# A change to a kernel

A Trainium2 kernel in Tile for eight cores. Each change is traced through the code before it is run; then its result is given, and at the end why.

## The reference

~~~python
import numpy as np
import jax
import jax.numpy as jnp
def _softmax(x, axis=-1):
    return jax.nn.softmax(x, axis=axis)
def _gelu(x):
    return jax.nn.gelu(x, approximate=True)
def _silu(x):
    return jax.nn.silu(x)
def _sigmoid(x):
    return jax.nn.sigmoid(x)
def _layernorm(x, axis=-1, eps=1e-05):
    m = jnp.mean(x, axis=axis, keepdims=True)
    v = jnp.var(x, axis=axis, keepdims=True)
    return (x - m) / jnp.sqrt(v + eps)
def _scatter_add(tgt, idx, src, axis=0):
    return tgt.at[idx].add(src)
def _segment_sum(src, seg, n):
    return jax.ops.segment_sum(src, seg, n)
kernel_name = 'mk_seq_postln_d1_jaxref_r8_d1ba2f'
def setup_float32(seed: int=0):
    np.random.seed(seed)
    _w = jnp.asarray
    def _L0_attn_setup():
        import jax, jax.numpy as jnp
        import numpy as np
        HIDDEN = 512
        NUM_HEADS = 32
        HEAD_DIM = HIDDEN // NUM_HEADS
        def _fp8_roundtrip(x):
            return x.astype(jnp.float8_e4m3fn).astype(jnp.float32)
        key = jax.random.key(0)
        ks = jax.random.split(key, 10)
        B, S = (2, 512)
        hidden_states = jax.random.normal(ks[0], (B, S, HIDDEN), dtype=jnp.float32)
        scale = 0.02
        def lin(kw, kb):
            w = jax.random.normal(kw, (HIDDEN, HIDDEN), dtype=jnp.float32) * scale
            b = jax.random.normal(kb, (HIDDEN,), dtype=jnp.float32) * scale
            return (w, b)
        wq, bq = lin(ks[1], ks[2])
        wk, bk = lin(ks[3], ks[4])
        wv, bv = lin(ks[5], ks[6])
        wl, bl = lin(ks[7], ks[8])
        wq, bq = (_fp8_roundtrip(wq), _fp8_roundtrip(bq))
        wk, bk = (_fp8_roundtrip(wk), _fp8_roundtrip(bk))
        wv, bv = (_fp8_roundtrip(wv), _fp8_roundtrip(bv))
        return {'hidden_states': hidden_states, 'wq': wq, 'bq': bq, 'wk': wk, 'bk': bk, 'wv': wv, 'bv': bv, 'wl': wl, 'bl': bl}
    _L0_attn_in = _L0_attn_setup()
    def _L0_ffn_setup():
        import jax, jax.numpy as jnp
        import numpy as np
        import math
        B, S, IN, OUT = (4, 256, 512, 512)
        E, R, K = (8, 64, 128)
        SCALE = 64.0 / 64.0
        MULTIPLIER = 1.0
        key = jax.random.key(0)
        ks = jax.random.split(key, 6)
        return {'x': jax.random.normal(ks[0], (B, S, IN), jnp.float32), 'W_org': jax.random.normal(ks[1], (OUT, IN), jnp.float32) * 0.02, 'lora_down': jax.random.normal(ks[2], (E, IN, R), jnp.float32) * 0.02, 'lora_up': jax.random.normal(ks[3], (E, R, OUT), jnp.float32) * 0.02, 'lora_keys': jax.random.normal(ks[4], (E, K), jnp.float32), 'Wq': jax.random.normal(ks[5], (K, IN), jnp.float32) * 0.02}
    _L0_ffn_in = _L0_ffn_setup()
    _d = {'L0_attn_hidden_states': _L0_attn_in['hidden_states'], 'L0_attn_wq': _L0_attn_in['wq'], 'L0_attn_bq': _L0_attn_in['bq'], 'L0_attn_wk': _L0_attn_in['wk'], 'L0_attn_bk': _L0_attn_in['bk'], 'L0_attn_wv': _L0_attn_in['wv'], 'L0_attn_bv': _L0_attn_in['bv'], 'L0_attn_wl': _L0_attn_in['wl'], 'L0_attn_bl': _L0_attn_in['bl'], 'L0_ffn_W_org': _L0_ffn_in['W_org'], 'L0_ffn_lora_down': _L0_ffn_in['lora_down'], 'L0_ffn_lora_up': _L0_ffn_in['lora_up'], 'L0_ffn_lora_keys': _L0_ffn_in['lora_keys'], 'L0_ffn_Wq': _L0_ffn_in['Wq']}
    _x0 = _d['L0_attn_hidden_states']
    _d['L0_attn_hidden_states'] = jax.random.normal(jax.random.fold_in(jax.random.key(0), 1), (4, 256, 512), dtype=_x0.dtype)
    del _x0
    return _d
def reference_float32(L0_attn_hidden_states, L0_attn_wq, L0_attn_bq, L0_attn_wk, L0_attn_bk, L0_attn_wv, L0_attn_bv, L0_attn_wl, L0_attn_bl, L0_ffn_W_org, L0_ffn_lora_down, L0_ffn_lora_up, L0_ffn_lora_keys, L0_ffn_Wq):
    def _L0_attn_ref(hidden_states, wq, bq, wk, bk, wv, bv, wl, bl):
        import jax, jax.numpy as jnp
        import numpy as np
        HIDDEN = 512
        NUM_HEADS = 32
        HEAD_DIM = HIDDEN // NUM_HEADS
        def _fp8_roundtrip(x):
            return x.astype(jnp.float8_e4m3fn).astype(jnp.float32)
        B, S, E = hidden_states.shape
        H, D = (NUM_HEADS, HEAD_DIM)
        q = (hidden_states @ wq.T + bq).reshape(B, S, H, D)
        k = (hidden_states @ wk.T + bk).reshape(B, S, H, D)
        v = (hidden_states @ wv.T + bv).reshape(B, S, H, D)
        latent = hidden_states @ wl.T + bl
        scores = jnp.einsum('bshd,bstd->bsht', q, k) / np.sqrt(D).astype(np.float32)
        probs = jax.nn.softmax(scores, axis=-1)
        context = jnp.einsum('bsht,bstd->bshd', probs, v).reshape(B, S, E)
        return context
    def _L0_ffn_ref(x, W_org, lora_down, lora_up, lora_keys, Wq):
        import jax, jax.numpy as jnp
        import numpy as np
        import math
        B, S, IN, OUT = (4, 256, 512, 512)
        E, R, K = (8, 64, 128)
        SCALE = 64.0 / 64.0
        MULTIPLIER = 1.0
        base = jnp.einsum('bsi,oi->bso', x, W_org)
        q = jnp.einsum('bi,ki->bk', x.mean(axis=1), Wq)
        scores = jnp.einsum('bk,ek->be', q, lora_keys) / math.sqrt(K)
        coeffs = jax.nn.softmax(scores, axis=-1)
        h = jnp.einsum('bsi,eir->bser', x, lora_down)
        delta = jnp.einsum('be,bser,ero->bso', coeffs, h, lora_up)
        return base + delta * (SCALE * MULTIPLIER)
    x = L0_attn_hidden_states
    x = _layernorm(x + _L0_attn_ref(x, L0_attn_wq, L0_attn_bq, L0_attn_wk, L0_attn_bk, L0_attn_wv, L0_attn_bv, L0_attn_wl, L0_attn_bl), axis=-1)
    x = _layernorm(x + _L0_ffn_ref(x, L0_ffn_W_org, L0_ffn_lora_down, L0_ffn_lora_up, L0_ffn_lora_keys, L0_ffn_Wq), axis=-1)
    return x
_drawn_inputs = setup_float32
def setup_float32(seed=0):
    import zlib
    import numpy as np
    out = dict(_drawn_inputs(seed))
    spreads = {}
    factors = {'L0_attn_wq': 3.133,
     'L0_attn_bq': 8.0,
     'L0_attn_wk': 2.825,
     'L0_attn_bk': 8.0,
     'L0_attn_bv': 8.0,
     'L0_ffn_lora_keys': 8.0,
     'L0_ffn_Wq': 8.0}
    for name, (base, spread) in spreads.items():
        noise = np.random.default_rng([zlib.crc32(name.encode()), seed]).standard_normal(out[name].shape)
        drawn = base * np.exp(spread * noise) if base else spread * noise
        out[name] = jnp.asarray(drawn.astype(out[name].dtype))
    for name, factor in factors.items():
        out[name] = (out[name] * factor).astype(out[name].dtype)
    return out
def setup_inputs():
    return {k: jnp.asarray(v).astype(jnp.bfloat16) for k, v in setup_float32(0).items()}
def reference(**inputs):
    out = reference_float32(**{k: v.astype(jnp.float32) for k, v in inputs.items()})
    return jax.tree.map(lambda v: v.astype(jnp.bfloat16), out)
~~~

## The kernel

This version passes the check below.

~~~python
from contextlib import ExitStack
import concourse.bass as bass
import concourse.tile as tile
from concourse import mybir
from concourse.libnrt import get_dma_mask_from_physical, logical_to_physical_core_id
from concourse.masks import make_identity
BF = mybir.dt.bfloat16
F32 = mybir.dt.float32
ACT = mybir.ActivationFunctionType
ALU = mybir.AluOpType
AX = mybir.AxisListType
ET = mybir.EngineType
MESH = ("core_a", "core_b")
EPS = 1e-5
def input_shard_spec():
    return {"L0_attn_hidden_states": (MESH, "hbm", None)}
def _route(arm, rank):
    node = arm.logical - arm.logical % 8 + rank
    phys = logical_to_physical_core_id(node)
    return phys % 8, arm.pa.rid, get_dma_mask_from_physical(arm.pa.phys, phys)
def kernel(tc: tile.TileContext, ins: dict, outs: list) -> None:
    nc = tc.nc
    x_d = ins["L0_attn_hidden_states"][:].flatten_outer_dims()
    w_d = [ins["L0_attn_w" + c][:].rearrange("(p c) i -> p c i", c=4) for c in "qkv"]
    wo_d = ins["L0_ffn_W_org"][:]
    down_d = ins["L0_ffn_lora_down"][:]
    up_d = ins["L0_ffn_lora_up"][:]
    keys_d = ins["L0_ffn_lora_keys"][:]
    fq_d = ins["L0_ffn_Wq"][:]
    out_d = outs[0][:].flatten_outer_dims()
    with tc.sbuf_pool(name="sb", bufs=1) as sb, tc.psum_pool(name="ps", bufs=1) as psp:
        keep = [psp.tile([128, 512], F32, name="bank%d" % b) for b in range(4)]
        early = tc.psum_pool(name="early", bufs=1)
        pool = early.__enter__()
        bank = [pool.tile([128, 512], F32, name="early%d" % b) for b in range(4)] + keep
        half = [b[:].bitcast(BF) for b in bank]
        recv = sb.tile([128, 8], F32, name="recv")
        gath = [sb.tile([128, 512], BF, name="gath%d" % r) for r in range(8)]
        mine = sb.tile([128, 512], BF, name="mine")
        coll = tc.collective(
            replica_groups=[list(range(8))],
            shared_outs=[recv[:]] + [g[:] for g in gath[1:]],
            sems=8,
        )
        order = tc.manual_schedule(engines={ET.PE, ET.Activation, ET.DVE, ET.SP})
        with order, ExitStack() as stack:
            x = sb.tile([128, 512], BF, name="x")
            w = [sb.tile([128, 4, 512], BF, name="w%d" % j) for j in range(3)]
            wz = sb.tile([128, 512], BF, name="wz")
            nc.vector.memset(wz[:], 0.0)
            bias = [sb.tile([128, 512], BF, name="bias%d" % j) for j in range(3)]
            for j in range(3):
                nc.vector.memset(bias[j][:], 0.0)
            ones = sb.tile([128, 128], BF, name="ones")
            nc.vector.memset(ones[:], 1.0)
            ident = sb.tile([128, 128], BF, name="ident")
            make_identity(nc, ident[:])
            nc.sync.dma_start(out=x[:], in_=x_d)
            for j, (c, queue) in enumerate(zip("qkv", (nc.sync, nc.sync, nc.gpsimd))):
                queue.dma_start(out=bias[j][0:1, :], in_=ins["L0_attn_b" + c][:].unsqueeze(0))
            fq = sb.tile([128, 512], BF, name="fq")
            keys = sb.tile([8, 128], BF, name="keys")
            wo = sb.tile([128, 4, 512], BF, name="wo")
            down = sb.tile([128, 8, 4, 64], BF, name="down")
            up = sb.tile([128, 4, 512], BF, name="up")
            for j in range(1, 3):
                for hf in range(2):
                    nc.sync.dma_start(
                        out=w[j][:, hf * 2 : hf * 2 + 2], in_=w_d[j][:, hf * 2 : hf * 2 + 2]
                    )
            nc.sync.dma_start(out=wo[:], in_=wo_d.rearrange("(c p) i -> p c i", p=128))
            nc.sync.dma_start(out=fq[:], in_=fq_d)
            nc.sync.dma_start(out=keys[:], in_=keys_d)
            nc.sync.dma_start(
                out=down[:].rearrange("p e c r -> p e (c r)"),
                in_=down_d.rearrange("e (p c) r -> p e (c r)", c=4),
            )
            nc.sync.dma_start(
                out=up[:],
                in_=up_d.rearrange("e r o -> (e r) o").rearrange("(c p) o -> p c o", p=128),
            )
            eps = sb.tile([128, 1], F32, name="eps")
            nc.vector.memset(eps[:], EPS)
            V = sb.tile([128, 32, 17], BF, name="V")
            nc.vector.memset(V[:, :, 16:17], 1.0)
            pmask = sb.tile([128, 2], F32, name="pmask")
            nc.vector.tensor_reduce(
                out=pmask[:],
                in_=ident[:].rearrange("p (a par d) -> p par a d", par=2, d=16),
                axis=AX.XY,
                op=ALU.add,
            )
            cc = stack.enter_context(coll)
            sem_x, sem_g = cc.sems[0], cc.sems
            for hf in range(2):
                nc.scalar.dma_start(
                    out=w[0][:, hf * 2 : hf * 2 + 2], in_=w_d[0][:, hf * 2 : hf * 2 + 2]
                )
            nc.scalar.preload_act_table_set("natural_log_exp_and_others")
            def vcopy(out, in_):
                nc.vector.tensor_copy(out=out, in_=in_)
            def acopy(out, in_):
                nc.scalar.copy(out=out, in_=in_)
            def busy(b, n):
                for _ in range(n):
                    nc.tensor.matmul(
                        bank[b][:], lhsT=wz[:, 0:128], rhs=wz[:], start=True, stop=True
                    )
            PS = {(0, 0): 4, (0, 1): 5, (1, 0): 6, (1, 1): 7, (2, 0): 0, (2, 1): 1}
            TB = {(0, 0): 0, (0, 1): 2, (1, 0): 0, (1, 1): 2, (2, 0): 0, (2, 1): 2}
            ps = {
                key: bank[b][:, 0:256].rearrange("p (c n) -> p c n", c=2) for key, b in PS.items()
            }
            def bias_mm(j, hf, start):
                nc.tensor.matmul(
                    ps[j, hf],
                    lhsT=ident[:, 0:1].to_broadcast([128, 128]),
                    rhs=bias[j][:].rearrange("p (q c) -> p c q", c=4)[:, hf * 2 : hf * 2 + 2],
                    start=start,
                    stop=not start,
                )
            busy(7, 3)
            xT = sb.tile([128, 4, 128], BF, name="xT")
            xTj = sb.tile([128, 4, 128], BF, name="xTj")
            hx = [half[b][:, 0:512].rearrange("p (c n) -> p c n", c=4) for b in range(8)]
            idj = ident[:].rearrange("p (tb j r) -> p j tb r", tb=4, j=4)
            for ic in range(4):
                nc.tensor.transpose(
                    hx[ic // 2][:, ic % 2, :], x[:, ic * 128 : (ic + 1) * 128], ident[:]
                )
            for ic in range(4):
                nc.tensor.transpose(hx[2][:, ic, :], x[:, ic * 128 : (ic + 1) * 128], idj)
            vcopy(xT[:, 0:2], hx[0][:, 0:2])
            acopy(xT[:, 2:4], hx[1][:, 0:2])
            vcopy(xTj[:], hx[2])
            wT = {}
            def trans_w(j, hf):
                for ic in range(4):
                    hb = half[TB[j, hf] + ic // 2].rearrange("p (i k m) -> p i k m", i=4, k=2)
                    for k in range(2):
                        nc.tensor.transpose(
                            hb[:, ic % 2, k, :],
                            w[j][:, hf * 2 + k, ic * 128 : (ic + 1) * 128],
                            ident[:],
                        )
                wT[j, hf] = sb.tile([128, 4, 2, 128], BF, name="wT%d%d" % (j, hf))
            def evac_w(j, hf, part):
                b = TB[j, hf] + part
                (vcopy, acopy)[part](
                    wT[j, hf][:, part * 2 : part * 2 + 2].rearrange("p i k m -> p (i k m)"),
                    half[b][:, 0:512],
                )
            hd = [sb.tile([128, 32, 16], BF, name="hd%d" % j) for j in range(2)]
            tm = {}
            def proj_mm(j, hf, first=False, last=True, ics=range(4)):
                for ic in ics:
                    nc.tensor.matmul(
                        ps[j, hf],
                        lhsT=(xTj if j == 2 else xT)[:, ic, :],
                        rhs=wT[j, hf][:, ic],
                        start=first and ic == 0,
                        stop=last and ic == 3,
                    )
            def proj_tm(j, hf, eng):
                tm[j, hf] = sb.tile([128, 2, 128], BF, name="tm%d%d" % (j, hf))
                eng(tm[j, hf][:], ps[j, hf])
            def proj_hd(j, hf):
                if j < 2:
                    out = hd[j][:, :, hf * 8 : hf * 8 + 8].rearrange("p t (c q) -> p c q t", c=2)
                else:
                    out = V[:, :, 0:16].rearrange("p t (q c) -> p c q t", c=4)
                    out = out[:, hf * 2 : hf * 2 + 2]
                nc.vector.transpose(out=out, in_=tm[j, hf][:].rearrange("p c (h q) -> p c q h", q=4))
            def dT(j, jj, b, k):
                nc.tensor.transpose(
                    hx[b][:, k, :],
                    hd[j][:, jj * 8 : jj * 8 + 8, :].rearrange("p t d -> p (t d)"),
                    ident[:],
                )
            trans_w(0, 0)
            evac_w(0, 0, 0)
            evac_w(0, 0, 1)
            trans_w(0, 1)
            evac_w(0, 1, 0)
            evac_w(0, 1, 1)
            trans_w(1, 0)
            evac_w(1, 0, 0)
            evac_w(1, 0, 1)
            bias_mm(0, 0, True)
            proj_mm(0, 0)
            proj_tm(0, 0, acopy)
            trans_w(1, 1)
            evac_w(1, 1, 0)
            evac_w(1, 1, 1)
            proj_hd(0, 0)
            bias_mm(0, 1, True)
            proj_mm(0, 1)
            proj_tm(0, 1, acopy)
            proj_hd(0, 1)
            bias_mm(1, 0, True)
            proj_mm(1, 0)
            proj_tm(1, 0, acopy)
            proj_hd(1, 0)
            bias_mm(1, 1, True)
            proj_mm(1, 1)
            proj_tm(1, 1, acopy)
            proj_hd(1, 1)
            qs = sb.tile([128, 4, 128], BF, name="qs")
            for jj in range(4):
                dT(0, jj, 4, jj)
            acopy(qs[:], hx[4])
            trans_w(2, 0)
            evac_w(2, 0, 0)
            for jj in range(4):
                dT(1, jj, 5 + jj // 3, jj % 3)
            trans_w(2, 1)
            ks = sb.tile([128, 4, 4, 2, 32], BF, name="ks")
            for e in range(2):
                nc.vector.tensor_scalar(
                    out=ks[:, 0:3, :, e, :],
                    in0=hx[5][:, 0:3].rearrange("p j (tb t) -> p j tb t", tb=4),
                    scalar1=pmask[:, e : e + 1],
                    scalar2=None,
                    op0=ALU.mult,
                )
                nc.scalar.activation(
                    ks[:, 3:4, :, e, :],
                    hx[6][:, 0:1].rearrange("p j (tb t) -> p j tb t", tb=4),
                    ACT.Copy,
                    scale=pmask[:, e : e + 1],
                )
            evac_w(2, 1, 0)
            evac_w(2, 0, 1)
            evac_w(2, 1, 1)
            S = [bank[4 + rg] for rg in range(4)]
            for rg in range(4):
                for j in range(4):
                    for tb in range(4):
                        nc.tensor.matmul(
                            S[rg][tb * 32 : tb * 32 + 32, 0:256].rearrange(
                                "p (e j t) -> p j e t", e=2, j=4
                            )[:, j],
                            lhsT=qs[rg * 32 : rg * 32 + 32, j, tb * 32 : tb * 32 + 32],
                            rhs=ks[rg * 32 : rg * 32 + 32, j, tb],
                            start=j == 0,
                            stop=False,
                            skip_group_check=True,
                        )
            nm = sb.tile([128, 4, 8], BF, name="nm")
            P = [sb.tile([128, 2, 128], BF, name="P%d" % rg) for rg in range(4)]
            PT = sb.tile([128, 4, 2, 128], BF, name="PT")
            def neg_max(rg):
                nc.vector.tensor_reduce(
                    out=nm[:, rg, :],
                    in_=S[rg][:, 0:256].rearrange("p (s t) -> p s t", t=32),
                    axis=AX.X,
                    op=ALU.max,
                    negate=True,
                )
            def sub_max(rg, act=True):
                nc.tensor.matmul(
                    S[rg][:, 0:256],
                    lhsT=ident[:],
                    rhs=nm[:, rg, :].unsqueeze(2).to_broadcast([128, 8, 32]),
                    start=False,
                    stop=True,
                    skip_group_check=True,
                )
                if act:
                    exp_p(rg)
            def exp_p(rg):
                nc.scalar.activation(
                    P[rg][:].rearrange("p b m -> p (b m)"), S[rg][:, 0:256], ACT.Exp, scale=0.25
                )
            def trans_p(rg):
                for e in range(2):
                    nc.tensor.transpose(hx[4 + rg][:, e, :], P[rg][:, e, :], ident[:])
            proj_mm(2, 0, first=True, last=False)
            bias_mm(2, 0, False)
            keysT = sb.tile([128, 2, 2, 4], BF, name="keysT")
            kps = bank[2][:, 0:16]
            for k in range(4):
                nc.tensor.matmul(
                    kps[:, k * 4 : k * 4 + 4],
                    lhsT=keys[:],
                    rhs=ident[0:8, (k // 2 + k) % 2 : 8 : 2],
                    start=True,
                    stop=True,
                )
            nc.scalar.activation(
                keysT[:].rearrange("p k m c -> p (k m c)"), kps, ACT.Copy,
                scale=128.0**-0.5 / 256.0,
            )
            proj_tm(2, 0, acopy)
            gps = bank[2][:, 64:128].rearrange("p (c e) -> p c e", c=4)
            gT = sb.tile([128, 4, 16], BF, name="gT")
            proj_mm(2, 1, first=True, last=False, ics=(0, 1))
            for c in range(4):
                nc.tensor.matmul(
                    gps[:, c, :],
                    lhsT=fq[:, c::4],
                    rhs=keysT[:].rearrange("p k m c -> p (k m c)"),
                    start=True,
                    stop=True,
                )
            acopy(gT[:], gps)
            neg_max(0)
            sub_max(0)
            neg_max(1)
            proj_mm(2, 1, first=False, last=False, ics=(2, 3))
            sub_max(1)
            bias_mm(2, 1, False)
            proj_tm(2, 1, acopy)
            for rg in range(2, 4):
                neg_max(rg)
                sub_max(rg)
                trans_p(rg - 2)
            proj_hd(2, 0)
            vcopy(PT[:, 0], hx[4][:, 0:2])
            proj_hd(2, 1)
            acopy(PT[:, 1], hx[5][:, 0:2])
            trans_p(2)
            vcopy(PT[:, 2], hx[6][:, 0:2])
            trans_p(3)
            acopy(PT[:, 3], hx[7][:, 0:2])
            early.__exit__(None, None, None)
            xv = x[:].rearrange("p (h d) -> p h d", d=16)
            dh = [slice(0, 8), slice(8, 16)]
            Y = [keep[2 + hf][:, 0:256].rearrange("p (h d) -> p h d", d=8) for hf in range(2)]
            def trans_wo(c, b):
                for oc in range(4):
                    nc.tensor.transpose(hx[b][:, oc, :], wo[:, oc, c::4], ident[:])
            def evac_wo(c, b):
                acopy(woT[:, c], half[b][:, 0:512])
            with tc.psum_pool(name="mid", bufs=1) as mid:
                O = mid.tile([128, 4, 512], F32, name="O")
                for rg in range(4):
                    for e in range(2):
                        for tb in range(4):
                            for j in range(4):
                                a = rg * 2 + e
                                nc.tensor.matmul(
                                    O[tb * 32 : tb * 32 + 32, j, a * 17 : a * 17 + 17],
                                    lhsT=PT[j * 32 : j * 32 + 32, rg, e, tb * 32 : tb * 32 + 32],
                                    rhs=V[j * 32 : j * 32 + 32, tb * 8 + a, :],
                                    start=True,
                                    stop=True,
                                )
                for hf in range(2):
                    nc.tensor.matmul(
                        Y[hf], lhsT=ident[:], rhs=xv[:, :, dh[hf]], start=True, stop=False
                    )
                woT = sb.tile([128, 4, 512], BF, name="woT")
                for c in range(2):
                    trans_wo(c, 4 + c)
                    evac_wo(c, 4 + c)
                rinv = sb.tile([128, 4, 8], F32, name="rinv")
                C = sb.tile([128, 4, 8, 16], BF, name="C")
                Ov = O[:, :, 0:136].rearrange("p j (a d) -> p j a d", d=17)
                nc.vector.reciprocal(rinv[:], Ov[:, :, :, 16])
                for hf in range(2):
                    ds = slice(hf * 8, hf * 8 + 8)
                    nc.vector.tensor_tensor(
                        out=C[:, :, :, ds],
                        in0=Ov[:, :, :, ds],
                        in1=rinv[:].unsqueeze(3).to_broadcast([128, 4, 8, 8]),
                        op=ALU.mult,
                    )
            ctx = sb.tile([128, 32, 16], BF, name="ctx")
            late = tc.psum_pool(name="late", bufs=1)
            pool = late.__enter__()
            bank = [pool.tile([128, 512], F32, name="late%d" % b) for b in range(4)] + keep
            half = [b[:].bitcast(BF) for b in bank]
            hx = [h[:, 0:512].rearrange("p (c n) -> p c n", c=4) for h in half]
            def busy2(b, n):
                for _ in range(n):
                    nc.tensor.matmul(
                        bank[b][:], lhsT=wz[:, 0:128], rhs=wz[:], start=True, stop=True
                    )
            st = sb.tile([128, 2, 6], F32, name="sta")
            ybf = sb.tile([128, 512], BF, name="ybf")
            Z = [bank[2 + hf][:, 0:256].rearrange("p (h d) -> p h d", d=8) for hf in range(2)]
            for hf in range(2):
                nc.tensor.matmul(
                    Z[hf], lhsT=ident[:], rhs=xv[:, :, dh[hf]], start=True, stop=False
                )
            for hf in range(2):
                ds = dh[hf]
                nc.vector.transpose(
                    out=ctx[:, :, ds].rearrange("p h d -> p d h"),
                    in_=C[:].rearrange("p j a d -> p d (j a)")[:, ds],
                )
                for t in (Y, Z):
                    nc.tensor.matmul(
                        t[hf], lhsT=ident[:], rhs=ctx[:, :, ds], start=False, stop=True
                    )
                acopy(ybf[:].rearrange("p (h d) -> p h d", d=16)[:, :, ds], Z[hf])
            trans_wo(2, 0)
            gsp = bank[3][:, 256:272]
            for c in range(4):
                nc.tensor.matmul(gsp, lhsT=ones[:], rhs=gT[:, c, :], start=c == 0, stop=c == 3)
            trans_wo(3, 1)
            gsum = sb.tile([128, 16], BF, name="gsum")
            for hf in range(2):
                nc.vector.bn_stats(out=st[:, hf, :], in_=keep[2 + hf][:, 0:256])
            mv = sb.tile([128, 2], F32, name="mva")
            nc.vector.bn_aggr(out=mv[:], in_=st[:])
            yc = sb.tile([128, 512], BF, name="yc")
            lv = sb.tile([128, 2], F32, name="lv")
            r = sb.tile([128, 1], BF, name="r")
            nrm = sb.tile([128, 1], BF, name="nrm")
            negm = sb.tile([128, 1], F32, name="negm")
            nc.scalar.activation(lv[:, 0:1], mv[:, 1:2], ACT.Ln, bias=eps[:])
            nc.scalar.activation(r[:], lv[:, 0:1], ACT.Exp, scale=-0.5)
            nc.vector.tensor_scalar(
                out=yc[:], in0=ybf[:], scalar1=mv[:, 0:1], scalar2=None, op0=ALU.subtract
            )
            nc.vector.tensor_scalar(
                out=negm[:], in0=mv[:, 0:1], scalar1=-1.0, scalar2=None, op0=ALU.mult
            )
            for q in range(2):
                vcopy(woT[:, 2, q * 256 : q * 256 + 256], half[0][:, q * 256 : q * 256 + 256])
            nc.scalar.activation(nrm[:], r[:], ACT.Copy, scale=negm[:])
            acopy(gsum[:], gsp)
            ycT = sb.tile([128, 4, 128], BF, name="ycT")
            for c in range(2):
                nc.tensor.transpose(hx[4][:, c, :], yc[:, c::4], ident[:])
            for c in range(4):
                nc.tensor.matmul(
                    bank[2][:, c : c + 1], lhsT=ybf[:, c::4], rhs=r[:], start=True, stop=True
                )
            for c in range(2, 4):
                nc.tensor.transpose(hx[5][:, c - 2, :], yc[:, c::4], ident[:])
            acopy(ycT[:, 0:2], hx[4][:, 0:2])
            yb = sb.tile([128, 4], BF, name="yb")
            vcopy(yb[:], bank[2][:, 0:4])
            for q in range(2):
                vcopy(woT[:, 3, q * 256 : q * 256 + 256], half[1][:, q * 256 : q * 256 + 256])
            acopy(ycT[:, 2:4], hx[5][:, 0:2])
            U = [bank[b][:, 0:256] for b in (6, 7)]
            os = [slice(0, 256), slice(256, 512)]
            for hf in range(2):
                nc.tensor.matmul(U[hf], lhsT=ident[:], rhs=yc[:, os[hf]], start=True, stop=False)
            sc = bank[3][:, 0:16]
            nc.tensor.matmul(
                sc, lhsT=nrm[:].to_broadcast([128, 128]), rhs=gsum[:], start=True, stop=False
            )
            for c in range(4):
                nc.tensor.matmul(
                    sc,
                    lhsT=yb[:, c : c + 1].to_broadcast([128, 128]),
                    rhs=gT[:, c, :],
                    start=False,
                    stop=c == 3,
                )
            part = sb.tile([128, 8], F32, name="part")
            vcopy(part[0:64, :], sc[0:64, 0:8])
            vcopy(part[64:128, :], sc[64:128, 8:16])
            n_x = None
            for arm in tc.SwitchCoreId([ET.Pool], n=128):
                pid, rid, mask = _route(arm, (arm.logical % 8) ^ 1)
                mask &= -mask
                n_x = bin(mask).count("1")
                cc.remote_dma(
                    recv[:], part[:], remote_sem=sem_x, pid=pid, routing_id=rid, dma_engine_mask=mask
                )
            cc.wait_inc(sem_x, n_x, acquire=[recv[:]])
            h = sb.tile([128, 512], BF, name="h")
            for hf, b in enumerate((0, 2)):
                for ic in range(4):
                    nc.tensor.matmul(
                        bank[b][:, 0:256].rearrange("p (e r) -> p e r", e=4),
                        lhsT=ycT[:, ic, :],
                        rhs=down[:, hf * 4 : hf * 4 + 4, ic, :],
                        start=ic == 0,
                        stop=ic == 3,
                    )
                (vcopy, acopy)[hf](h[:, hf * 256 : hf * 256 + 256], bank[b][:, 0:256])
            hb = [hx[(4, 5)[c % 2]][:, c // 2, :] for c in range(4)]
            def base_mm(ic):
                for hf in range(2):
                    nc.tensor.matmul(
                        U[hf], lhsT=ycT[:, ic, :], rhs=woT[:, ic, os[hf]], start=False, stop=False
                    )
            base_mm(0)
            for c in range(4):
                nc.tensor.transpose(hb[c], h[:, c * 128 : c * 128 + 128], ident[:])
                if c % 2:
                    base_mm(c // 2 + 1)
            base_mm(3)
            eps2 = sb.tile([128, 1], F32, name="eps2")
            nc.vector.tensor_scalar(
                out=eps2[:], in0=mv[:, 1:2], scalar1=EPS, scalar2=EPS, op0=ALU.add, op1=ALU.mult
            )
            tot = sb.tile([128, 8], F32, name="tot")
            gm = sb.tile([128, 1], F32, name="gm")
            nc.vector.tensor_tensor_reduce(
                out=tot[:], in0=part[:], in1=recv[:], scale=-1.0, scalar=3.0e38,
                op0=ALU.add, op1=ALU.min, accum_out=gm[:],
            )
            ge = sb.tile([128, 8], F32, name="ge")
            gs = sb.tile([128, 1], F32, name="gs")
            nc.scalar.activation(ge[:], tot[:], ACT.Exp, bias=gm[:], scale=-1.0, accum_out=gs[:])
            cf = sb.tile([128, 4], F32, name="cf")
            nc.vector.reciprocal(gs[:], gs[:])
            nc.scalar.activation(cf[:], ge[:, 0:4], ACT.Copy, scale=gs[:])
            hT = [sb.tile([128, 128], BF, name="hT%d" % c) for c in range(4)]
            for c in (0, 2):
                nc.vector.tensor_scalar(
                    out=hT[c][:],
                    in0=hb[c],
                    scalar1=ge[:, c : c + 1],
                    scalar2=gs[:],
                    op0=ALU.mult,
                    op1=ALU.mult,
                )
                nc.scalar.activation(
                    hT[c + 1][:], hb[c + 1], ACT.Copy, scale=cf[:, c + 1 : c + 2]
                )
            st2 = sb.tile([128, 2, 6], F32, name="stb")
            for c, hf in ((0, 0), (1, 0), (0, 1), (2, 0), (3, 0), (1, 1), (2, 1), (3, 1)):
                nc.tensor.matmul(
                    U[hf],
                    lhsT=hT[c][:],
                    rhs=up[:, c, hf * 256 : hf * 256 + 256],
                    start=False,
                    stop=c == 3,
                )
            ubf = sb.tile([128, 512], BF, name="ubf")
            for hf in range(2):
                nc.vector.bn_stats(out=st2[:, hf, :], in_=U[hf])
                acopy(ubf[:, os[hf]], U[hf])
            mv2 = sb.tile([128, 2], F32, name="mvb")
            nc.vector.bn_aggr(out=mv2[:], in_=st2[:])
            r2 = sb.tile([128, 1], F32, name="r2")
            nc.scalar.activation(lv[:, 1:2], mv2[:, 1:2], ACT.Ln, bias=eps2[:])
            nc.scalar.activation(r2[:], lv[:, 1:2], ACT.Exp, scale=-0.5)
            nc.vector.tensor_scalar(
                out=mine[:],
                in0=ubf[:],
                scalar1=mv2[:, 0:1],
                scalar2=r2[:],
                op0=ALU.subtract,
                op1=ALU.mult,
            )
            for arm in tc.SwitchCoreId([ET.Pool, ET.SP, ET.Activation], n=128):
                rk = arm.logical % 8
                if rk:
                    if rk % 2 == 0:
                        nc.gpsimd.tensor_copy(out=mine[0:1, 0:1], in_=mine[0:1, 0:1])
                    pid, rid, mask = _route(arm, 0)
                    cc.remote_dma(
                        gath[rk][:], mine[:], remote_sem=sem_g[rk], pid=pid, routing_id=rid,
                        dma_engine_mask=mask,
                    )
                else:
                    nc.sync.dma_start(out=out_d[0:128, :], in_=mine[:])
                    for k, s in enumerate((1, 3, 5, 4, 7, 2, 6)):
                        src = logical_to_physical_core_id(arm.logical + s)
                        n = bin(get_dma_mask_from_physical(src, arm.pa.phys)).count("1")
                        cc.wait_inc(sem_g[s], n, acquire=[gath[s][:]])
                        q = nc.scalar if k in (1, 3) else nc.sync
                        q.dma_start(out=out_d[s * 128 : (s + 1) * 128, :], in_=gath[s][:])
            late.__exit__(None, None, None)
~~~

## The check

Each version is built for the chip and then run in the instruction-level simulator with its race detector on. The run must end, and the outputs must be finite and agree with the reference within bounds. A version can fail by a data race, a semaphore race, a deadlock, NaN or inf, wrong values, a read of memory that it has not written, or a refusal by the build. The simulator fills memory that was never written with NaN and refuses most reads of bytes that still belong to an earlier tile. Tile gives a tile its slot at its first write; tiles of one tag take their slots in the order in which the code first writes them, while other ready work may be reordered; a deadlock over slots is found when the kernel is built.

## Change 1, to the kernel above

~~~diff
--- before.py
+++ after.py
@@ -213,6 +213,7 @@
             evac_w(2, 0, 0)
             for jj in range(4):
                 dT(1, jj, 5 + jj // 3, jj % 3)
+            evac_w(2, 0, 1)
             trans_w(2, 1)
             ks = sb.tile([128, 4, 4, 2, 32], BF, name="ks")
             for e in range(2):
@@ -230,8 +231,22 @@
                     scale=pmask[:, e : e + 1],
                 )
             evac_w(2, 1, 0)
-            evac_w(2, 0, 1)
             evac_w(2, 1, 1)
+            keysT = sb.tile([128, 2, 2, 4], BF, name="keysT")
+            kps = bank[7][:, 256:272]
+            for k in range(4):
+                nc.tensor.matmul(
+                    kps[:, k * 4 : k * 4 + 4],
+                    lhsT=keys[:],
+                    rhs=ident[0:8, (k // 2 + k) % 2 : 8 : 2],
+                    start=True,
+                    stop=True,
+                )
+            nc.scalar.activation(
+                keysT[:].rearrange("p k m c -> p (k m c)"), kps, ACT.Copy,
+                scale=128.0**-0.5 / 256.0,
+            )
+            proj_mm(2, 0, first=True, last=False, ics=(0, 1, 2))
             S = [bank[4 + rg] for rg in range(4)]
             for rg in range(4):
                 for j in range(4):
@@ -275,26 +290,10 @@
             def trans_p(rg):
                 for e in range(2):
                     nc.tensor.transpose(hx[4 + rg][:, e, :], P[rg][:, e, :], ident[:])
-            proj_mm(2, 0, first=True, last=False)
-            bias_mm(2, 0, False)
-            keysT = sb.tile([128, 2, 2, 4], BF, name="keysT")
-            kps = bank[2][:, 0:16]
-            for k in range(4):
-                nc.tensor.matmul(
-                    kps[:, k * 4 : k * 4 + 4],
-                    lhsT=keys[:],
-                    rhs=ident[0:8, (k // 2 + k) % 2 : 8 : 2],
-                    start=True,
-                    stop=True,
-                )
-            nc.scalar.activation(
-                keysT[:].rearrange("p k m c -> p (k m c)"), kps, ACT.Copy,
-                scale=128.0**-0.5 / 256.0,
-            )
+            proj_mm(2, 0, ics=(3,))
             proj_tm(2, 0, acopy)
-            gps = bank[2][:, 64:128].rearrange("p (c e) -> p c e", c=4)
+            gps = bank[2][:, 0:64].rearrange("p (c e) -> p c e", c=4)
             gT = sb.tile([128, 4, 16], BF, name="gT")
-            proj_mm(2, 1, first=True, last=False, ics=(0, 1))
             for c in range(4):
                 nc.tensor.matmul(
                     gps[:, c, :],
@@ -304,25 +303,28 @@
                     stop=True,
                 )
             acopy(gT[:], gps)
+            proj_mm(2, 1, first=True, last=False, ics=(0, 1))
             neg_max(0)
             sub_max(0)
+            proj_mm(2, 1, last=False, ics=(2,))
             neg_max(1)
-            proj_mm(2, 1, first=False, last=False, ics=(2, 3))
             sub_max(1)
-            bias_mm(2, 1, False)
+            proj_mm(2, 1, ics=(3,))
             proj_tm(2, 1, acopy)
-            for rg in range(2, 4):
-                neg_max(rg)
-                sub_max(rg)
-                trans_p(rg - 2)
+            neg_max(2)
+            sub_max(2)
+            trans_p(0)
+            neg_max(3)
+            sub_max(3)
+            trans_p(1)
+            trans_p(2)
             proj_hd(2, 0)
             vcopy(PT[:, 0], hx[4][:, 0:2])
             proj_hd(2, 1)
-            acopy(PT[:, 1], hx[5][:, 0:2])
-            trans_p(2)
-            vcopy(PT[:, 2], hx[6][:, 0:2])
+            vcopy(PT[:, 1], hx[5][:, 0:2])
+            acopy(PT[:, 2], hx[6][:, 0:2])
             trans_p(3)
-            acopy(PT[:, 3], hx[7][:, 0:2])
+            vcopy(PT[:, 3], hx[7][:, 0:2])
             early.__exit__(None, None, None)
             xv = x[:].rearrange("p (h d) -> p h d", d=16)
             dh = [slice(0, 8), slice(8, 16)]
@@ -350,6 +352,13 @@
                     nc.tensor.matmul(
                         Y[hf], lhsT=ident[:], rhs=xv[:, :, dh[hf]], start=True, stop=False
                     )
+                    nc.tensor.matmul(
+                        Y[hf],
+                        lhsT=ident[:, 0:1].to_broadcast([128, 128]),
+                        rhs=bias[2][:].rearrange("p (h d) -> p h d", d=16)[:, :, dh[hf]],
+                        start=False,
+                        stop=False,
+                    )
                 woT = sb.tile([128, 4, 512], BF, name="woT")
                 for c in range(2):
                     trans_wo(c, 4 + c)
@@ -379,22 +388,15 @@
                     )
             st = sb.tile([128, 2, 6], F32, name="sta")
             ybf = sb.tile([128, 512], BF, name="ybf")
-            Z = [bank[2 + hf][:, 0:256].rearrange("p (h d) -> p h d", d=8) for hf in range(2)]
-            for hf in range(2):
-                nc.tensor.matmul(
-                    Z[hf], lhsT=ident[:], rhs=xv[:, :, dh[hf]], start=True, stop=False
-                )
             for hf in range(2):
                 ds = dh[hf]
                 nc.vector.transpose(
                     out=ctx[:, :, ds].rearrange("p h d -> p d h"),
                     in_=C[:].rearrange("p j a d -> p d (j a)")[:, ds],
                 )
-                for t in (Y, Z):
-                    nc.tensor.matmul(
-                        t[hf], lhsT=ident[:], rhs=ctx[:, :, ds], start=False, stop=True
-                    )
-                acopy(ybf[:].rearrange("p (h d) -> p h d", d=16)[:, :, ds], Z[hf])
+                nc.tensor.matmul(
+                    Y[hf], lhsT=ident[:], rhs=ctx[:, :, ds], start=False, stop=True
+                )
             trans_wo(2, 0)
             gsp = bank[3][:, 256:272]
             for c in range(4):
@@ -403,6 +405,7 @@
             gsum = sb.tile([128, 16], BF, name="gsum")
             for hf in range(2):
                 nc.vector.bn_stats(out=st[:, hf, :], in_=keep[2 + hf][:, 0:256])
+                acopy(ybf[:].rearrange("p (h d) -> p h d", d=16)[:, :, dh[hf]], Y[hf])
             mv = sb.tile([128, 2], F32, name="mva")
             nc.vector.bn_aggr(out=mv[:], in_=st[:])
             yc = sb.tile([128, 512], BF, name="yc")
~~~

### Trace

1. Hunks in order.
- Hunk 1: `evac_w(2, 0, 1)` (ACT, early bank 1 to `wT[2,0][:, 2:4]`) moves ahead of `trans_w(2, 1)`.
- Hunk 2: its old place is emptied. `keysT`/`kps` move up, with `kps` now `bank[7][:, 256:272]`. `proj_mm(2, 0, first=True, last=False, ics=(0, 1, 2))` now runs before the score matmuls.
- Hunk 3: `bias_mm(2, 0, False)` and the old `kps` code go. `proj_mm(2, 0, ics=(3,))` closes the group, and `gps` becomes `bank[2][:, 0:64]`.
- Hunk 4: `proj_mm(2, 1)` is split into (0,1), (2), (3). `bias_mm(2, 1, False)` goes. `trans_p(2)` moves up, and the copies into `PT[:, 1]`, `PT[:, 2]` and `PT[:, 3]` change engine.
- Hunk 5: a matmul with `rhs=bias[2]...` is added into `Y[hf]` (banks 6 and 7).
- Hunk 6: the `Z` tiles and their matmuls go; `ctx` goes into `Y` only.
- Hunk 7: `ybf` is copied from `Y[hf]` after each `bn_stats`.

2. Hunk 1. Does the moved evacuation read finished data? `trans_w(2, 0)` writes `half[0]` for ic 0,1 and `half[1]` for ic 2,3, and comes earlier in PE order. The ACT copy depends on the ic 2,3 transposes alone, and those need `w[2]`, `ident` and an emptied bank. `trans_w(2, 1)` uses `TB[2,1] = 2`, so banks 2 and 3. The move makes no cycle and disturbs no bank.

3. Hunk 2, `kps` in bank 7. `bank` is early0-3 followed by keep0-3, so bank 7 is `keep[3]`. Earlier content: `ps[1,1]`, columns 0:256, read by `proj_tm(1, 1, acopy)`. The `dT(1, ...)` targets are 5 + jj//3 = 5, 5, 5, 6, so bank 7 holds nothing live. Four matmuls write columns 256-259 up to 268-271, each with `start=True`. Each clears the bank's bits but not its data, as the Trainium skill's PSUM page states, and none accumulates, so the sixteen columns are right. ACT reads them, and `S[3]` in the same bank is written later by PE. The tile is one tensor, so Tile's bank-level tracking orders that read against the write. `keys` is loaded by a DMA issued well above. The new `kps` is sound.

4. Does `kps` harm `S[3]`? The `S[3]` matmuls come later in PE order. At j = 0 `start=True` clears the quadrant's bank bits; j = 1, 2, 3 then meet clear bits in their own columns and overwrite. `sub_max(3)` adds over columns 0:256, all set by then. The leftover columns 256:272 are not read again.

5. `proj_mm(2, 0, ..., ics=(0, 1, 2))` writes `ps[2,0]`, bank 0 columns 0:256. Bank 0 held the `trans_w(2, 0)` data; `evac_w(2, 0, 0)` is issued above on DVE and the bank overlap makes PE await it. ic 0,1 need that part of `wT[2,0]`, ic 2 needs part 1 from ACT, and both copies stand above. `start` is true at ic 0. `ics=(3,)` has default `first=False, last=True`, so it adds and stops. No other write to bank 0 falls in between: `S` uses banks 4-7 and `kps` bank 7. The group survives.

6. `gps` at `bank[2][:, 0:64]`: bank 2's last content is the part-0 data of `trans_w(2, 1)`, read by `evac_w(2, 1, 0)` earlier on DVE. The four 16-column outputs are disjoint, each starting and stopping. `ps[2,1]` is bank 1, started at ic 0, continued at 1, 2 and stopped at 3; `wT[2,1]` is complete by then. Nothing else writes bank 1 meanwhile.

7. The new order of the `trans_p` calls. `trans_p(2)` writes `hx[6]`, bank 6, after `exp_p(2)` on ACT has read `S[2]`; `P[2]` supplies its input. PE reaches it after `sub_max(3)`, which needs `neg_max(3)` on DVE, issued before any `PT` copy. The chain runs forward on each engine. `PT[:, 0..3]` are all written before the `O` matmuls, and DVE or ACT may read PSUM.

8. Hunk 5, operand legality. `ident[:, 0:1].to_broadcast([128, 128])` has ones in contraction row 0 only, so the product is row 0 of `bias[2]` on every output row. `bias[2]` was zeroed and its row 0 loaded by DMA. `rhs` has shape [128, 32, 8], 256 columns, like `Y[hf]`. The group is start, middle, then `ctx` with `stop=True`. Banks 6 and 7 are untouched between, since `trans_wo` uses 4 and 5 there. So `Y[hf]` gains exactly bv[h*16 + d] at output (h, d).

9. Is that the same quantity as the removed `bias_mm(2, ...)`? The old code added bv to v before the attention product. The reference has `v = (...).reshape(B, S, H, D)`, `scores = einsum('bshd,bstd->bsht')` and `context = einsum('bsht,bstd->bshd', probs, v)`. The summed index t runs over heads at one position s, not over positions. The bias of v at (t, d) is bv[t*16 + d], which varies with t. The exact contribution is sum over t of probs[s,h,t] * bv[t*16 + d].

10. The change adds bv[h*16 + d]. Rows of `probs` sum to one, but that removes the weighting only for a bias that does not depend on t. Sequence attention has such a bias; this one does not. Take h = 0, d = 0: the reference mixes bv[0], bv[16], ..., bv[496] by the weights, while the kernel adds bv[0] alone. Could the kernel's V layout hide another meaning? `V[:, :, 0:16]`, the row-permuted `xTj` and the 32-wide `t` in `neg_max` serve that same head mix, and the earlier version added the bias ahead of it. The two are not equal.

11. How large is it? bv is 0.02 normal times 8, so about 0.16. q is about 0.02*3.133*sqrt(512) = 1.42 and k about 1.28, so scores over sqrt(16) have spread about 1.8: weights are spread over several heads, and not concentrated on t = h. The true bias term then has spread around 0.08 and varies by position; the added one has 0.16. The difference is roughly 0.18 per element against x + context of about 1.03. The layer norm does not remove an error that varies along its axis, and the residual carries it into the second norm and the output. That is above a tenth of the output's scale, far past bf16 rounding.

12. Hunks 6 and 7. With `Z` gone, `ybf` reads `Y[hf]` after its stop. `bn_stats` on DVE and `acopy` on ACT read one bank; the Trainium skill warns that two engines' reads collide there, and Tile serialises a same-bank pair within a tensor. `U` later overwrites banks 6 and 7 by PE, after `yc`, which needs `ybf`. `gsp` in late bank 3 and the `yb` columns in late bank 2 are each written before they are read. No semaphore or remote transfer is altered.

13. Weighing. Scheduling, banks and operands close. The one fault is algebraic and certain on every schedule: the value bias is moved past a softmax that sums over heads, where it is not constant. Values stay finite. The forecast is wrong values, with a slim chance that the bounds are loose enough to admit the error.

Verdict before the run: it gives wrong values (chance of passing: 5 in 100).

### Result

The version gave wrong values.

~~~text
AssertionError: relative error 1.738637e-01 > 2e-2
assert 0.1738637078119372 < 0.02
~~~

## Trying a fix

Steps 9 to 11 found this fault. The relative error 1.738637e-01 against the bound 2e-2 fits the `bias[2]` matmul into `Y[hf]`, placed after the head-mixing softmax. The repair must add the value bias to `ps[2, 0]` and `ps[2, 1]` before `proj_tm` reads them.

~~~diff
--- before.py
+++ after.py
@@ -247,5 +247,6 @@
                 scale=128.0**-0.5 / 256.0,
             )
-            proj_mm(2, 0, first=True, last=False, ics=(0, 1, 2))
+            bias_mm(2, 0, True)
+            proj_mm(2, 0, last=False, ics=(0, 1, 2))
             S = [bank[4 + rg] for rg in range(4)]
             for rg in range(4):
@@ -304,5 +305,6 @@
                 )
             acopy(gT[:], gps)
-            proj_mm(2, 1, first=True, last=False, ics=(0, 1))
+            bias_mm(2, 1, True)
+            proj_mm(2, 1, last=False, ics=(0, 1))
             neg_max(0)
             sub_max(0)
@@ -353,11 +355,4 @@
                         Y[hf], lhsT=ident[:], rhs=xv[:, :, dh[hf]], start=True, stop=False
                     )
-                    nc.tensor.matmul(
-                        Y[hf],
-                        lhsT=ident[:, 0:1].to_broadcast([128, 128]),
-                        rhs=bias[2][:].rearrange("p (h d) -> p h d", d=16)[:, :, dh[hf]],
-                        start=False,
-                        stop=False,
-                    )
                 woT = sb.tile([128, 4, 512], BF, name="woT")
                 for c in range(2):
~~~

`bias_mm` with `True` opens each group over all 256 columns, the four projections add to it, and ic 3 stops it, so V carries its bias before the softmax weights it. `Y[hf]` keeps its identity start and its `ctx` stop. No tile is added. Banks 0 and 1 must be evacuated before the bias matmuls, and bank tracking orders that. The remaining risk is a second numeric fault in the new schedule that the large error hid. Chance of passing: 94 in 100.

The patched version passed the check.

The pass confirms that bv weighted by `probs` gives values within the bound; the patched version was not run on a chip. The patch cures the fault and adds no ordering. It gives up the part of the change that moved the value bias into `Y[hf]`. The early `kps`, the split groups and the removal of `Z` stay, but no run tested any of them alone. The code shows no other place to mend.

## Why change 1 failed

A bias leaves the product `jnp.einsum('bsht,bstd->bshd', probs, v)` only when it is constant along the summed index t. The rule comes from the reference code. Before the change, `bias_mm(2, 0, False)` and `bias_mm(2, 1, False)` put bv into v ahead of that product. A chip would compute the same wrong sum, since the error is in the arithmetic and not in ordering; not run.

The trace in hindsight. Steps 9 and 10 hold and decided the case: the summed index is the head. The size worked out in step 11 was close to what the run reported, though its 0.08 was an estimate of how far the softmax spreads and not a count.

The patched version keeps `kps` in bank 7, the split `proj_mm` groups, `gps` at column 0, the reordered `trans_p(2)` and the removal of `Z`. Its pass agrees with steps 2 to 4, 6, 7 and 12 in the simulator. In steps 5 and 6 the groups are opened otherwise than those steps say: `bias_mm(2, 0, True)` and `bias_mm(2, 1, True)` now open the two groups that ic 0 opened before. No second fault appeared.

To carry over. When a change moves a value bias past the softmax product, check from the reference's einsum which index is summed: unit row sums free the bias only if it is constant along that index, and here that index is the head.
